# Stage order of the shared-expert work around the end of attention and through the second FFN, with two extra ScalarE waits

A Trainium2 kernel in raw Bass, reviewed for correctness before it was run.

## The reference

~~~python
import numpy as np
import jax
import jax.numpy as jnp
def _softmax(x, axis=-1):
    return jax.nn.softmax(x, axis=axis)
def _gelu(x):
    return jax.nn.gelu(x, approximate=True)
def _silu(x):
    return jax.nn.silu(x)
def _sigmoid(x):
    return jax.nn.sigmoid(x)
def _layernorm(x, axis=-1, eps=1e-05):
    m = jnp.mean(x, axis=axis, keepdims=True)
    v = jnp.var(x, axis=axis, keepdims=True)
    return (x - m) / jnp.sqrt(v + eps)
def _scatter_add(tgt, idx, src, axis=0):
    return tgt.at[idx].add(src)
def _segment_sum(src, seg, n):
    return jax.ops.segment_sum(src, seg, n)
kernel_name = 'mk_macaron_d1_jaxref_r8_3e8491'
def setup_inputs(seed: int=0):
    np.random.seed(seed)
    _w = jnp.asarray
    def _L0_attn_setup():
        import jax, jax.numpy as jnp
        import numpy as np
        TOPK = 32
        NEG = -1e+30
        def hadamard(x):
            d = x.shape[-1]
            shape = x.shape
            x = x.reshape(-1, d)
            h = 1
            while h < d:
                x = x.reshape(-1, d // (2 * h), 2, h)
                a, b = (x[:, :, 0, :], x[:, :, 1, :])
                x = jnp.stack([a + b, a - b], axis=2).reshape(-1, d)
                h *= 2
            return (x * d ** (-0.5)).reshape(shape)
        key = jax.random.key(seed)
        ks = jax.random.split(key, 8)
        D, S, B = (256, 256, 1)
        Hi, Di, H, hd = (16, 128, 16, 128)
        w = 0.02
        return {'x': jax.random.normal(ks[0], (B, S, D), jnp.float32), 'wq_idx': jax.random.normal(ks[1], (D, Hi * Di), jnp.float32) * w, 'wk_idx': jax.random.normal(ks[2], (D, Di), jnp.float32) * w, 'w_iw': jax.random.normal(ks[3], (D, Hi), jnp.float32) * w, 'wq': jax.random.normal(ks[4], (D, H * hd), jnp.float32) * w, 'wk': jax.random.normal(ks[5], (D, hd), jnp.float32) * w, 'wv': jax.random.normal(ks[6], (D, hd), jnp.float32) * w, 'wo': jax.random.normal(ks[7], (H * hd, D), jnp.float32) * w}
    _L0_attn_in = _L0_attn_setup()
    def _L0_ffn_setup():
        import jax, jax.numpy as jnp
        import numpy as np
        B, S, D = (4, 64, 256)
        E, K, H = (8, 2, 176)
        HS = 2 * 176
        ALPHA = 0.001
        W_SCALE = 0.02
        def _moe_forward(hidden_states, gate_w, w_gate, w_up, w_down, sw_gate, sw_up, sw_down):
            b, s, d = hidden_states.shape
            x = hidden_states.reshape(-1, d)
            T = x.shape[0]
            logits = x @ gate_w
            scores = jax.nn.softmax(logits, axis=-1)
            topk_w, topk_idx = jax.lax.top_k(scores, K)
            mask = jax.nn.one_hot(topk_idx, E, dtype=scores.dtype).sum(axis=1)
            ce = mask.mean(axis=0)
            Pi = scores.mean(axis=0)
            aux_loss = (Pi * ce * E).sum() * ALPHA
            comb = jnp.zeros((T, E), dtype=x.dtype)
            comb = comb.at[jnp.arange(T)[:, None], topk_idx].add(topk_w)
            g = jax.nn.silu(jnp.einsum('td,edh->teh', x, w_gate)) * jnp.einsum('td,edh->teh', x, w_up)
            routed = jnp.einsum('teh,ehd,te->td', g, w_down, comb)
            shared = jax.nn.silu(x @ sw_gate) * (x @ sw_up) @ sw_down
            out = (routed + shared).reshape(b, s, d)
            return (out, aux_loss)
        key = jax.random.key(seed)
        ks = jax.random.split(key, 8)
        rn = lambda k, sh: jax.random.normal(k, sh, dtype=jnp.float32)
        return {'hidden_states': rn(ks[0], (B, S, D)), 'gate_w': rn(ks[1], (D, E)) * W_SCALE, 'w_gate': rn(ks[2], (E, D, H)) * W_SCALE, 'w_up': rn(ks[3], (E, D, H)) * W_SCALE, 'w_down': rn(ks[4], (E, H, D)) * W_SCALE, 'sw_gate': rn(ks[5], (D, HS)) * W_SCALE, 'sw_up': rn(ks[6], (D, HS)) * W_SCALE, 'sw_down': rn(ks[7], (HS, D)) * W_SCALE}
    _L0_ffn_in = _L0_ffn_setup()
    _d = {'L0_attn_x': _L0_attn_in['x'], 'L0_attn_wq_idx': _L0_attn_in['wq_idx'], 'L0_attn_wk_idx': _L0_attn_in['wk_idx'], 'L0_attn_w_iw': _L0_attn_in['w_iw'], 'L0_attn_wq': _L0_attn_in['wq'], 'L0_attn_wk': _L0_attn_in['wk'], 'L0_attn_wv': _L0_attn_in['wv'], 'L0_attn_wo': _L0_attn_in['wo'], 'L0_ffn_gate_w': _L0_ffn_in['gate_w'], 'L0_ffn_w_gate': _L0_ffn_in['w_gate'], 'L0_ffn_w_up': _L0_ffn_in['w_up'], 'L0_ffn_w_down': _L0_ffn_in['w_down'], 'L0_ffn_sw_gate': _L0_ffn_in['sw_gate'], 'L0_ffn_sw_up': _L0_ffn_in['sw_up'], 'L0_ffn_sw_down': _L0_ffn_in['sw_down']}
    _x0 = _d['L0_attn_x']
    _d['L0_attn_x'] = jax.random.normal(jax.random.fold_in(jax.random.key(seed), 1), (8, 256, 256), dtype=_x0.dtype)
    del _x0
    return _d
def reference(L0_attn_x, L0_attn_wq_idx, L0_attn_wk_idx, L0_attn_w_iw, L0_attn_wq, L0_attn_wk, L0_attn_wv, L0_attn_wo, L0_ffn_gate_w, L0_ffn_w_gate, L0_ffn_w_up, L0_ffn_w_down, L0_ffn_sw_gate, L0_ffn_sw_up, L0_ffn_sw_down):
    def _L0_attn_ref(x, wq_idx, wk_idx, w_iw, wq, wk, wv, wo):
        import jax, jax.numpy as jnp
        import numpy as np
        TOPK = 32
        NEG = -1e+30
        def hadamard(x):
            d = x.shape[-1]
            shape = x.shape
            x = x.reshape(-1, d)
            h = 1
            while h < d:
                x = x.reshape(-1, d // (2 * h), 2, h)
                a, b = (x[:, :, 0, :], x[:, :, 1, :])
                x = jnp.stack([a + b, a - b], axis=2).reshape(-1, d)
                h *= 2
            return (x * d ** (-0.5)).reshape(shape)
        B, S, D = x.shape
        Di = wk_idx.shape[-1]
        Hi = w_iw.shape[-1]
        hd = wk.shape[-1]
        H = wq.shape[-1] // hd
        qi = hadamard((x @ wq_idx).reshape(B, S, Hi, Di))
        ki = hadamard(x @ wk_idx)
        iw = x @ w_iw
        logits = jax.nn.relu(jnp.einsum('bthd,bsd->bhts', qi, ki))
        I = jnp.einsum('bth,bhts->bts', iw, logits)
        t = jnp.arange(S)
        causal = t[None, :, None] >= t[None, None, :]
        I = jnp.where(causal, I, NEG)
        vals, idx = jax.lax.top_k(I, TOPK)
        valid = vals > NEG / 2
        q = (x @ wq).reshape(B, S, H, hd)
        k = x @ wk
        v = x @ wv
        gather = jax.vmap(lambda kk, ii: kk[ii])
        k_sel, v_sel = (gather(k, idx), gather(v, idx))
        scores = jnp.einsum('bthd,btkd->bhtk', q, k_sel) * hd ** (-0.5)
        scores = jnp.where(valid[:, None], scores, NEG)
        p = jax.nn.softmax(scores, axis=-1)
        o = jnp.einsum('bhtk,btkd->bthd', p, v_sel)
        return o.reshape(B, S, H * hd) @ wo
    def _L0_ffn_ref(hidden_states, gate_w, w_gate, w_up, w_down, sw_gate, sw_up, sw_down):
        import jax, jax.numpy as jnp
        import numpy as np
        B, S, D = (4, 64, 256)
        E, K, H = (8, 2, 176)
        HS = 2 * 176
        ALPHA = 0.001
        W_SCALE = 0.02
        def _moe_forward(hidden_states, gate_w, w_gate, w_up, w_down, sw_gate, sw_up, sw_down):
            b, s, d = hidden_states.shape
            x = hidden_states.reshape(-1, d)
            T = x.shape[0]
            logits = x @ gate_w
            scores = jax.nn.softmax(logits, axis=-1)
            topk_w, topk_idx = jax.lax.top_k(scores, K)
            mask = jax.nn.one_hot(topk_idx, E, dtype=scores.dtype).sum(axis=1)
            ce = mask.mean(axis=0)
            Pi = scores.mean(axis=0)
            aux_loss = (Pi * ce * E).sum() * ALPHA
            comb = jnp.zeros((T, E), dtype=x.dtype)
            comb = comb.at[jnp.arange(T)[:, None], topk_idx].add(topk_w)
            g = jax.nn.silu(jnp.einsum('td,edh->teh', x, w_gate)) * jnp.einsum('td,edh->teh', x, w_up)
            routed = jnp.einsum('teh,ehd,te->td', g, w_down, comb)
            shared = jax.nn.silu(x @ sw_gate) * (x @ sw_up) @ sw_down
            out = (routed + shared).reshape(b, s, d)
            return (out, aux_loss)
        out, _aux = _moe_forward(hidden_states, gate_w, w_gate, w_up, w_down, sw_gate, sw_up, sw_down)
        return out
    x = L0_attn_x
    x = x + 0.5 * _L0_ffn_ref(_layernorm(x, axis=-1), L0_ffn_gate_w, L0_ffn_w_gate, L0_ffn_w_up, L0_ffn_w_down, L0_ffn_sw_gate, L0_ffn_sw_up, L0_ffn_sw_down)
    x = x + _L0_attn_ref(_layernorm(x, axis=-1), L0_attn_wq_idx, L0_attn_wk_idx, L0_attn_w_iw, L0_attn_wq, L0_attn_wk, L0_attn_wv, L0_attn_wo)
    x = x + 0.5 * _L0_ffn_ref(_layernorm(x, axis=-1), L0_ffn_gate_w, L0_ffn_w_gate, L0_ffn_w_up, L0_ffn_w_down, L0_ffn_sw_gate, L0_ffn_sw_up, L0_ffn_sw_down)
    return x
_drawn_inputs = setup_inputs
def setup_inputs(seed=0):
    import zlib
    import numpy as np
    out = dict(_drawn_inputs(seed))
    spreads = {}
    factors = {'L0_attn_wq': 8.0,
     'L0_attn_wk': 8.0,
     'L0_ffn_gate_w': 8.0,
     'L0_ffn_w_gate': 8.0,
     'L0_ffn_w_up': 8.0,
     'L0_ffn_w_down': 8.0,
     'L0_ffn_sw_gate': 2.748,
     'L0_ffn_sw_up': 2.726,
     'L0_ffn_sw_down': 2.718}
    for name, (base, spread) in spreads.items():
        noise = np.random.default_rng([zlib.crc32(name.encode()), seed]).standard_normal(out[name].shape)
        drawn = base * np.exp(spread * noise) if base else spread * noise
        out[name] = jnp.asarray(drawn.astype(out[name].dtype))
    for name, factor in factors.items():
        out[name] = (out[name] * factor).astype(out[name].dtype)
    return out
~~~

## The kernel before

This version passed the check below.

Parts that the change does not touch are left out, as marked.

~~~python
import numpy as np
import concourse.bass as bass
import concourse.mybir as mybir
from collections import Counter
from contextlib import ExitStack
T = 2048
D = 256
DW = D + 2
NG = 4
GT = 512
NH = 16
NE = 8
HE = 176
NT = 39
NX = 7
BLOCK = 2432
PLACES = ([4608 + BLOCK * e for e in range(8)], [0, 2432, 4864, 8192, 10624, 13056, 16384, 18816])
ROOM = 2176
SPARE = NE * ROOM
CLEAR = 9
CLEARS = -(-(SPARE // 128 + 1) // CLEAR)
WHOLE = -(-(T - NE * 127) // 128)
BATCHES = (((0, 1), (2, 3)), ((0, 1), (2,), (3,)))
NEG = -1e30
MARK = -3e38
SCALE = float(128) ** -0.5
EPS = 1e-5
TILES = [(b, h, 384 * b + 128 * h, 128 * (h + 1)) for b in range(2) for h in range(2)]
APART = ((0, 0, 0), (1, 0, 0), (1, 0, 1))
def order():
    def bring(*names):
        return [("bring", q) for q in names]
    def split(eh, el, *names):
        return [("split", q, eh, el) for q in names]
    def high(*names):
        return [("hi", q, "act") for q in names]
    def low(*names):
        return [("lo", q, "dve") for q in names]
    def lifts(*names):
        return [("lift", q) for q in names if q[3]]
    def centre(key, g, at, *engines):
        k = 4 // len(engines)
        return [("centre", key, g, at, eng, k * i, k) for i, eng in enumerate(engines)]
    def part(n, q):
        return ("ex", n, q // 2, q % 2)
    def scatters(n, *groups):
        return [st for r in range(2) for g in groups for st in
                [("tag", n, g)] * r + [("scatter", n, i, r) for i in range(4 * g, 4 * g + 4)]]
    def marks(n, *groups):
        return [("mark", n, g, 0) for g in groups]
    def spread(n, g, r):
        return [("scatter", n, i, r) for i in range(4 * g, 4 * g + 4)]
    def shared(n, groups, fills, begun=0, between=lambda s, behind: ()):
        tasks = [(g, i) for g in groups for i in range(3)]
        for s in range(len(tasks) + 2):
# ... lines 56 to 72 left out
    def sparse(n, fills):
        for j in range(NT + 2):
# ... lines 75 to 84 left out
            yield from fills(j)
    def prefetch(n):
        return [("fetch", n, j) for j in range(NX - 1)]
    parts = [part(0, 2 * x_ + p) for p in range(2) for x_ in range(NE)]
    def part_of(what, *ks):
        return [(what, 0, (0, 1, 3)[k // 3], k % 3) for k in ks]
    yield from [("load", q) for q in ("x0", "x1", "gw", "ident", "iw")]
    yield from bring(("sh", 0, 0), ("sh", 0, 1)) + [("load", "row"), ("load", "upper")] + bring(("sh", 0, 2))
    yield from [("load", "x2"), ("load", "x3")] + bring(*parts)
    yield from [("warm", 30), ("tokens",)]
    yield from [("stats", "m0", 0, 4, 0), ("stats", "m0", 4, 4, 4), ("gates",), ("root", 0, 0, 8)]
    yield from high(("sh", 0, 0)) + [("moments", "m0", 0, 8, 0)] + centre("m0", 0, 0, "dve", "act") + centre("m0", 1, 4, "dve")
    yield from [("flip", "m0", 0, 4, 5), ("flip", "m0", 1, 6, 7)] + low(("sh", 0, 0)) + high(("sh", 0, 1))
    yield from [("logits", 0, 0, 1), ("blank", 0), ("zfill", 0)] + high(("sh", 0, 2)) + [("logits", 0, 1, 3)]
    yield from low(("sh", 0, 1), ("sh", 0, 2)) + [("gu", 0, 0, 0), ("stats", "m0", 12, 2, 12), ("means", 2)]
    yield from [("unturn", 0, 0, 1), ("unturn", 0, 1, 1), ("untwist", 0, 0, 1), ("pick", 0, 0), ("gv", 0, 0, 0)]
    yield from part_of("gu", 1) + part_of("tm", 0) + [("sel", 0, 0), ("shift", 0, 0)] + part_of("gu", 2) + [("squares", 2)]
    yield from part_of("tm", 1) + [("raise", 0, 0), ("stats", "m0", 14, 2, 14)]
    yield from [("count", 0, 0, 6), ("place", 0, 0, 6), ("choose", 0, 0)] + marks(0, 0, 1) + scatters(0, 0, 1)
    yield from [("root", 1, 8, 8)] + part_of("down", 0) + part_of("gu", 3) + [("moments", "m0", 8, 8, 8)]
    yield from part_of("tm", 2) + centre("m0", 3, 12, "dve", "act") + centre("m0", 2, 8, "dve", "act")
    yield from part_of("down", 1) + [("flip", "m0", 3, 6, 7)] + part_of("tm", 3) + high(parts[0])
    yield from [("flip", "m0", 2, 6, 7), ("logits", 0, 3, 1)] + low(parts[0]) + high(parts[1])
    yield from part_of("down", 2) + [("deposit", 0, 0), ("logits", 0, 2, 3)] + high(parts[2])
    yield from [("unturn", 0, 3, 6), ("unturn", 0, 2, 6), ("untwist", 0, 1, 6)]
    yield from high(parts[3]) + part_of("gu", 4) + [("pick", 0, 1)] + part_of("down", 3) + [("sel", 0, 1), ("shift", 0, 1)]
    yield from part_of("tm", 4) + [("raise", 0, 1), ("count", 0, 1, 6), ("place", 0, 1, 6), ("choose", 0, 1)] + marks(0, 2, 3)
    yield from spread(0, 2, 0) + spread(0, 3, 0) + [("tag", 0, 2)] + spread(0, 2, 1) + [("index", 0, 0), ("index", 0, 1)]
    yield from [("tag", 0, 3)] + spread(0, 3, 1) + high(*parts[4:6]) + part_of("gu", 5) + [("tables", 0), ("tail", 0)]
    yield from part_of("tm", 5) + part_of("down", 4) + high(*parts[6:9]) + low(*parts[1:3]) + part_of("gu", 6) + [("offs", 0, 7)]
    yield from low(parts[3]) + part_of("tm", 6) + part_of("down", 5) + [("deposit", 0, 1)] + high(*parts[9:12]) + low(parts[4])
    yield from part_of("gu", 7) + low(*parts[5:7]) + part_of("tm", 7) + part_of("down", 6) + high(*parts[12:16])
    yield from low(*parts[7:9]) + part_of("gu", 8) + low(*parts[9:11]) + lifts(*parts[8:10]) + part_of("tm", 8)
    yield from [("turn_x", 0, 0), ("turn_x", 0, 1)] + part_of("down", 7) + low(*parts[11:14]) + lifts(*parts[10:14])
    yield from part_of("down", 8) + [("deposit", 0, 3)] + prefetch(0)
    def fill2(j):
        names = [("sm", 1)] + [("wqi", k) for k in range(4)]
        late = [("sm", 0), ("wqi", 4), ("wqi", 5), ("wqi", 6)]
        if j >= 6 and j % 4 == 2:
# ... lines 124 to 154 left out
    yield from centre("a", 0, 0, "dve", "act") + [("gain", 0, 1, 0)]
    def fill3(s, late):
        if (s, late) == (0, 0):
            yield from bring(("wqi", 7))
# ... lines 159 to 332 left out
        yield from ahead_to(U + 2 if U < 32 else U + 3)
        if idx and u == 0:
            yield ("l", gi, 2)
        if U < len(pieces):
            yield from high(pieces[U])
        for k in {0: (1, 2), 11: ()}.get(U, (U + 2,)):
            if k < len(pieces):
                yield from bring(pieces[k])
        if U in (8, 9):
            yield from centre("a", 3, 12, "act", "act")[U - 8:U - 7]
        if u in (11, 12) and g < 2:
            yield from centre("q", g + 1, 4 * g + 4, "act", "act")[u - 11:u - 10]
        if u == 13 and g < 2:
            yield from begin_topk(g + 2)
        yield from third
    yield from [("gu", 1, 0, 0), ("wo", 61), ("pv", 62), ("flip_p", 63), ("gv", 1, 0, 0), ("wo", 62), ("pv", 63)]
    yield from [("gu", 1, 0, 1), ("wo", 63), ("gv", 1, 0, 1)]
    yield ("second",)
    yield from [("refill", x) for x in range(3, NE)] + [st for st in later if st]
    norm3 = centre("m1", 3, 12, "dve", "act")
    def between4(s, behind):
        if (s, behind) == (0, "gu"):
            yield from [(p, "m1", 12, 4, 12) for p in ("stats", "rough", "moments")] + norm3[:1]
        elif (s, behind) == (0, "tm"):
            yield from norm3[1:]
        elif (s, behind) == (1, "tm"):
            yield ("flip", "m1", 3, 6, 7)
        elif (s, behind) == (3, "gu"):
            yield from [("shift", 1, 2), ("raise", 1, 2), ("count", 1, 2, 7), ("place", 1, 2, 7), ("choose", 1, 2)] + marks(1, 3)
            yield from scatters(1, 3)
    def fill4(s, late):
        if (s, late) == (2, 0):
            yield from [("logits", 1, 3, 6), ("pick", 1, 2), ("sel", 1, 2)]
        elif (s, late) == (4, 0):
            yield ("tables", 1)
        elif (s, late) == (6, 0):
            yield ("offs", 1, 6)
        elif (s, late) == (9, 1):
            yield from prefetch(1) + [("turn_x", 1, 0), ("index", 1, 0)]
        elif (s, late) == (10, 1):
            yield from [("turn_x", 1, 1), ("index", 1, 1)]
    yield from shared(1, [0, 1, 2], fill4, 2, between4)
    def fill5(j):
        if j in (25, 26, 28, 29, 35, 36):
            yield ("read", 1, *divmod((25, 26, 28, 29, 35, 36).index(j), 2))
        elif j == 38:
            yield ("gu", 1, 3, 0)
        elif j == 39:
            yield from [("store", 0, 0), ("tm", 1, 3, 0)]
        if 28 <= j < NT:
            yield sums.pop(0)
    sums = [("sum", 1, g, *divmod(i, 4)) for g in range(2) for i in range(8)]
    yield from sparse(1, fill5)
    yield from [("read", 1, 3, 0), ("read", 1, 3, 1)] + sums + [("store", 1, 0), ("sum", 1, 2, 0), ("sum", 1, 2, 1), ("store", 2, 0)]
    def fill6(s, late):
        if (s, late) == (4, 0):
            yield from [("sum", 1, 3, 0), ("sum", 1, 3, 1)]
# ... lines 390 to 467 left out
def macaron_kernel(nc, x, cst_in, row_in, gw_in, wsh_in, wex_in, wqi_in, ws_in, wiw_in, wq_in, wo_in, out):
# ... lines 469 to 473 left out
    ALU = mybir.AluOpType
    ACT = mybir.ActivationFunctionType
    AX = mybir.AxisListType
# ... lines 477 to 479 left out
    with ctx:
        def sb(name, shape, dt=f32, stack=ctx):
            return stack.enter_context(nc.sbuf_tensor(name, shape, dt))
        def dram(name, shape, dt=f32):
            return nc.dram_tensor(name, shape, dt, kind="Internal").ap()
# ... lines 485 to 493 left out
        X = sb("X", [128, 16, D])
        with ExitStack() as fs:
            XN23 = sb("XN23", [128, 2, 4, DW], f32, fs)
        with ExitStack() as fs:
            RAW = sb("RAW", [128, 31232], f32, fs)
        RT = sb("RT", [128, 7168], f32r)
        RR = sb("RR", [128, 24064], f32r)
        R1 = RR[:, 0:21504]
        RAWT, RAWR = RAW[:, 0:7168], RAW[:, 7168:31232]
# ... lines 503 to 509 left out
        SEL = sb("SEL", [128, 16, NE], bf16)
        TOT = sb("TOT", [128, 4, NE], bf16)
        XI = sb("XI", [128, 2, 16], u32)
        IDX = sb("IDX", [128, 8], u32)
        TAGS = sb("TAGS", [128, 2, 16, 2])
# ... lines 515 to 517 left out
        PA = sb("PA", [128, 2816])
        ROW = sb("ROW", [128, 120])
# ... lines 520 to 522 left out
        PS = [ctx.enter_context(nc.psum_tensor(f"ps{i}", [128, 512], f32)) for i in range(8)]
        XG = [dram(f"xg{n}", [SPARE + 128, DW]) for n in range(2)]
        YR = [dram(f"yr{n}", [2 * T + 128 * NT, D]) for n in range(2)]
        KEPT = dram("kept", [NE, 128, BLOCK])
        XN = carve(PA, 0, (4, DW))
# ... lines 528 to 536 left out
        OFF, ROWS, CNTR = (PA[0:1, b + 40 * k:b + 40 * k + num].bitcast(i32) for k, num in enumerate((NT, NT, NE)))
        EPSC = PA[:, b + 88:b + 89]
# ... lines 539 to 543 left out
        class Work:
            def __init__(self, FA, RA):
                F = lambda o, *shape: carve(FA, o, shape)
# ... lines 547 to 556 left out
        with ExitStack() as fs:
            A = lambda name, shape, dt=f32: sb(name, shape, dt, fs)
            SP = A("SP", [128, 2, 2, 384])
            W = [PA[:, 2048:2816], A("W", [128, 768])]
            PTH = R1[:, 16384:17152].rearrange("p (h n) -> p h n", h=2)
            PTL = R1[:, 17152:17920].rearrange("p (h n) -> p h n", h=2)
            OH, OL = R1[:, 17920:18432], R1[:, 18432:18944]
            QIH = R1[:, 18944:19200].rearrange("p (b n) -> p b n", b=2)
            QIL = R1[:, 19200:19456].rearrange("p (b n) -> p b n", b=2)
            QH = R1[:, 19456:20480].rearrange("p (r b n) -> p r b n", r=4, b=2)
            QL = R1[:, 20480:21504].rearrange("p (r b n) -> p r b n", r=4, b=2)
            QF = A("QF", [128, 4, 2, 128])
            KF = A("KF", [128, 2, 128])
            KH, KL = A("KH", [128, GT], f32r), A("KL", [128, GT], f32r)
            VH, VL = A("VH", [128, 4, 128], f32r), A("VL", [128, 4, 128], f32r)
            M8 = A("M8", [128, 4, 8])
            NB, SM, RC = (A(q, [128, 2, 4]) for q in ("NB", "SM", "RC"))
            R = A("R", [128, 2, 384])
            with ExitStack() as gs:
                KIH, KIL = sb("KIH", [128, GT], f32r, gs), sb("KIL", [128, GT], f32r, gs)
                IW = sb("IW", [128, 4, NH], f32, gs)
            with ExitStack() as gs:
                K2 = sb("K2", [128, 4, DW], f32, gs)
            I, IM = PA[:, 0:768], PA[:, 768:1536]
            KIF, QIF = carve(PA, 1536, (2, 128)), carve(PA, 1792, (2, 128))
        with ExitStack() as fs:
            FA = sb("FA", [128, 4362], f32, fs)
            M1 = Work(FA, sb("RA", [128, 3072], f32r, fs))
        MOE = [M0, M1]
        BLANK = [stage[:].rearrange("p a b -> p (a b)")[:, 512:512 + DW], stage[:, 0, 0:DW]]
        IDLE = stage[:, 1, 2:256].bitcast(bf16)
        LT = [stage[0:2 * NE, 0, 0:GT], stage[0:2 * NE, 1, 256:256 + GT]]
        SHELF = [stage[:, 0, 0:512], stage[:, 1, 256:768]]
        NORMED = [XN, xn, XN23[:, 0], XN23[:, 1], carve(stage[:].rearrange("p a b -> p (a b)"), 0, (4, D)),
                  K2, carve(FA, 0, (4, DW))]
        BACK = [XN[:, :, 0:D], xn[:, :, 0:D]]
        BACK += [carve(a_, o, (4, D)) for a_, o in ((RAWT, 4608), (RAWT, 5632), (RAWR, 21504), (RAWR, 22528),
                                                    (RAWR, 0), (RAWR, 1024))]
        SLOTS = [(xh[:, k], xl[:, k]) for k in range(2)]
# ... lines 596 to 608 left out
        S = {q: ctx.enter_context(nc.semaphore(f"s_{q}")) for q in names}
# ... lines 610 to 638 left out
        PLAIN = sum(3 for g in range(NG) if plain_parts(0, g))
# ... lines 640 to 679 left out
        GU = [st for st in stages if st[0] == "gu"]
        UP = [("gv", *st[1:]) if st[1:] in APART else st for st in GU]
        TURNS = {}
# ... lines 683 to 685 left out
        LOGITS = {st[1:3]: st for st in stages if st[0] == "logits" and st[1] == 1}
        LOGITS.update({(0, g): st for st in stages if st[0] == "untwist" for g in BATCHES[0][st[2]]})
        WIDE = {st[2]: st for st in stages if st[0] == "logits" and st[1] == 0}
        LAST = [[st for st in stages if st[0] == "count" and st[1] == m][-1] for m in range(2)]
        OFFS = [st for st in stages if st[0] == "offs"]
        PLACED = {(st[1], g): at[st].get("place", 0) + 1 for st in stages if st[0] == "place" for g in BATCHES[st[1]][st[2]]}
        CENTRED = {}
# ... lines 693 to 695 left out
        MARKED = {st[1:]: at[st].get("mark", 0) + 1 for st in stages if st[0] == "mark"}
        WEIGHED = {(st[1], g): at[st].get("choose", 0) + 1 for st in stages if st[0] == "choose"
# ... lines 698 to 717 left out
        def _(e):
# ... lines 719 to 728 left out
            def split_x(w, o, h, key, g):
                H, L = SLOTS[slot(key, g)]
                return [(w[:, o + 128 * dc:o + 128 * dc + 128], w[:, h + o + 128 * dc:h + o + 128 * dc + 128],
                         H[:, dc, :], L[:, dc, :]) for dc in range(2)]
            def narrow(bank, key, g, w, k):
                H, L = SLOTS[slot(key, g)]
# ... lines 735 to 744 left out
            for st in stages:
# ... lines 746 to 765 left out
                elif kind == "logits" and a[0] == 0:
# ... lines 767 to 769 left out
                    H, L = SLOTS[slot("m0", g)]
# ... lines 771 to 792 left out
                elif kind == "count":
                    m, q, bank = a
                    groups = BATCHES[m][q]
                    o, num = 4 * groups[0], 4 * len(groups)
                    t.wait_ge(S["selected"], n.get("count", 0) + 1)
                    t.wait_ge(S["ones"], 1)
                    t.wait_ge(S["upperb"], 1)
# ... lines 800 to 824 left out
                elif kind == "down":
# ... lines 826 to 828 left out
                    GH, GL = MOE[m].GH, MOE[m].GL
                    if plain_parts(m, g):
                        t.wait_ge(*tm_done(n.get("down", 0)))
                    else:
                        t.wait_ge(S["gl"], n.get("down", 0) + 1 - PLAIN)
                        t.wait_ge(*lo_of(("dn", 0, i) if m == 0 else ("sh", 1, i)))
                    for c in range(4):
# ... lines 836 to 845 left out
                        ins = plain(y, GL[:, k3, sl], w[:, 512:768], False, i == 2)
                    ins.then_inc(S["down"], 1)
                elif kind == "turn_x":
                    m, j = a
# ... lines 850 to 856 left out
                elif kind == "hidden":
                    m, j = a
                    t.wait_ge(S["off"], m + 1)
                    regs[m, j] = e.value_load(OFF[0:1, j:j + 1], min_val=0, max_val=max(PLACES[m]))
                    t.wait_ge(*drained(("turn_x", m, j), j % 2))
                    if j == 0 and m == 0:
                        for x_ in range(NE):
# ... lines 864 to 870 left out
                    for dc in range(2):
                        H, L = (v[:, j % 3, 128 * dc:128 * dc + 128] for v in (MOE[m].XTH, MOE[m].XTL))
# ... lines 873 to 885 left out
                elif kind == "sink":
# ... lines 887 to 894 left out
                    H, L = MOE[m].GTH[:, j % 2, :], MOE[m].GTL[:, j % 2, :]
# ... lines 896 to 900 left out
                elif kind == "project":
# ... lines 902 to 907 left out
                    H, L = SLOTS[slot(key, g)]
# ... lines 909 to 947 left out
                elif kind == "l":
# ... lines 949 to 954 left out
                    F, H, L = (QF[:, h % 4], QH[:, h % 4], QL[:, h % 4]) if g < 2 else (QIF, QIH, QIL)
# ... lines 956 to 958 left out
                elif kind == "scores":
                    U = a[0]
# ... lines 961 to 964 left out
                    for i in range(2):
# ... lines 966 to 968 left out
                        free(1 + i)
                        products(1 + i, b, QF[:, h % 4], QH[:, h % 4], QL[:, h % 4], KF, KH, KL).then_inc(S["sc"], 1)
                elif kind == "flip_p":
                    U = a[0]
# ... lines 973 to 980 left out
                elif kind == "pv":
                    U = a[0]
                    g, u = divmod(U, 16)
                    b = u % 2
                    t.wait_ge(S["vl"], 2 * g + 2)
                    t.wait_ge(*drained(("flip_p", U), 3))
                    t.wait_ge(*drained(("flip_p", U), 4))
                    free(5)
                    o2 = PS[5][:, :].rearrange("p (h n) -> p h n", h=2)
                    three(o2[:, :, :], [(VH[:, 2 * b, :], VL[:, 2 * b, :], PTH[:, :, 0:256], PTL[:, :, 0:256])],
                          True, False)
                    three(o2[:, :, 128:256], [(VH[:, 2 * b + 1, :], VL[:, 2 * b + 1, :], PTH[:, :, 256:384],
                                               PTL[:, :, 256:384])], False, True).then_inc(S["ov"], 1)
                elif kind == "wo":
                    U = a[0]
                    g, u = divmod(U, 16)
                    j, b = divmod(u, 2)
                    bank = 6 + b
                    t.wait_ge(*drained(("pv", U), 5))
                    if j == 0:
                        free(bank)
                    for i in range(2):
                        h = 2 * j + i
                        t.wait_ge(*lo_of(("wo", h // 2)))
                        w = weight(("wo", h // 2))[2]
                        wh = w[:, 256 * (h % 2):256 * (h % 2) + 256]
# ... lines 1007 to 1015 left out
        def _(e):
# ... lines 1017 to 1019 left out
            for st in stages:
# ... lines 1021 to 1027 left out
                elif kind == "logits" and a[0] == 0:
                    m, g, bank = a
                    t.wait_ge(S["turnable"], n.get("logits", 0) + 1)
                    t.wait_ge(S["gate"], n.get("unturn", 0))
                    copy(LT[g % 2], PS[bank][0:2 * NE, :]).then_inc(S[f"bank{bank}"], 1)
# ... lines 1033 to 1037 left out
                elif kind == "centre" and a[3] == "act":
                    key, g, o, _, from_, num = a
                    t.wait_ge(S["rstd"], n["moments"])
                    t.wait_ge(S["xt"], n.get(("flipped", buffer(key, g)), 0))
                    if key == "a":
                        t.wait_ge(S["sct1"], 128)
                    elif key == "q":
                        t.wait_ge(S["lo_pool"], n[("lo", "pool")])
                        t.wait_ge(S["lo_dve"], n[("lo", "dve")])
                    elif (key, g) == ("m1", 1):
                        t.wait_ge(S["lgp"], 128)
# ... lines 1049 to 1057 left out
                elif kind in ("split", "hi") and a[1] == "act":
# ... lines 1059 to 1066 left out
                    high, _, raw = halves_of(name)
                    copy(high, raw).then_inc(S["hi_act"], 1)
                elif kind == "lift":
                    _, w, dst = weight(a[0])
# ... lines 1071 to 1075 left out
                elif kind == "root":
                    k, o, num = a
                    t.wait_ge(S["var"], n["stats"])
                    t.wait_ge(S["spread"], n.get("squares", 0))
                    e.activation(nt[:, o:o + num, 1], mv[:, o:o + num, 1], ACT.Sqrt, bias=EPSC).then_inc(S["rooted"], 1)
# ... lines 1081 to 1093 left out
                    for i in range(4):
                        ins = e.activation(M0.XS[i][:, 0:D], X[:, 4 * g + i, :], ACT.Square, scale=1.0 / 16,
                                           bias=nt[:, 4 * g + i, 2:3], accum_out=mv[:, 4 * g + i, 1:2])
                    ins.then_inc(S["spread"], 1)
                elif kind == "raise":
                    r = span(*a)
                    t.wait_ge(S["shifted"], n.get("raise", 0) + 1)
                    e.activation(EX[:, r, :], EX[:, r, :], ACT.Exp).then_inc(S["expd"], 1)
                    e.activation(m2[:, r], m2[:, r], ACT.Exp).then_inc(S["raised"], 1)
                elif kind == "tm":
                    m, g, i = a
                    s, c = task(st), n.get("tm", 0)
                    t.wait_ge(S["gu"], 2 * c + 1)
                    t.wait_ge(*tm_done(c - 2))
                    t.wait_ge(S["tg"], n.get("turn_g", 0))
                    t.wait_ge(S["idx"], n.get("sink", 0))
                    e.activation(MOE[m].SM[:, s % 2, :], PS[s % 2][:, :], ACT.Silu).then_inc(S[f"bank{s % 2}"], 1)
                elif kind == "gh":
                    m, g, i = a
                    s, c = task(st), n.get("gh", 0) + PLAIN
                    t.wait_ge(*tm_done(c))
                    t.wait_ge(S["down"], c - 2)
                    copy(MOE[m].GH[:, s % 3, :], MOE[m].TM[:, s % 2, :]).then_inc(S["gh"], 1)
                elif kind == "turn_x":
                    m, j = a
                    c = NT * m + j
                    t.wait_ge(S["tx"], c + 1)
                    t.wait_ge(S["hid"], c - 2)
                    if j < 2 and m:
                        t.wait_ge(S["down"], n["down"])
                    copy(MOE[m].XTH[:, j % 3, :], PS[j % 2][:, 0:256]).then_inc(S["xth"], 1)
                elif kind == "hidden":
                    m, j = a
                    c = NT * m + j
                    t.wait_ge(S["hid"], c + 1)
                    t.wait_ge(S["tg"], c - 1)
                    if j == 0:
                        t.wait_ge(*tm_done(n["tm"] - 1))
                    e.activation(MOE[m].S[:, j % 2, :], PS[2 + j % 2][:, 0:176], ACT.Silu).then_inc(S["sil"], 1)
                elif kind == "turn_g":
# ... lines 1134 to 1143 left out
                elif kind == "attention":
                    t.wait_ge(S["down"], n["down"])
                    t.wait_ge(S["kept"], 16 * NE)
                    t.wait_ge(S["gl"], n["gl"])
                    for k in range(4):
                        t.wait_ge(S[f"yst{k}"], 16 * len(range(k, NT, 4)))
# ... lines 1150 to 1152 left out
                elif kind == "project":
                    which, g = a
                    c = n.get("project", 0)
                    XF, XH = ((KIF, KIH), (KF, KH))[which]
                    t.wait_ge(S["kproj"], c + 1)
                    t.wait_ge(S["lgp"], 2 * n.get("l", 0) if which == 0 else 0)
                    t.wait_ge(S["sc"], 2 * n.get("scores", 0) if which == 1 else 0)
                    bank = banks(st)[0]
                    p2 = PS[bank][:, :].rearrange("p (b n) -> p b n", b=2)
# ... lines 1162 to 1171 left out
                elif kind in ("qi", "q"):
                    if kind == "qi":
# ... lines 1174 to 1176 left out
                        if g < 2:
                            F, H = QF[:, h % 4], QH[:, h % 4]
                            t.wait_ge(S["lgp"], 2 * (c - 3))
                        else:
                            F, H = QIF, QIH
                            t.wait_ge(S["lgp"], 2 * c)
                    else:
                        c = a[0]
                        h = c % 16
                        F, H = QF[:, h % 4], QH[:, h % 4]
                        t.wait_ge(S["qp"], c + 1)
                        t.wait_ge(S["lgp"], 58 + 2 * h if c < 4 else 0)
                        t.wait_ge(S["sc"], 4 * ((c - 4) // 2) + 3 + c % 2 if c >= 4 else 0)
                    p2 = PS[banks(st)[0]][:, :].rearrange("p (b z n) -> p b z n", b=2, z=2)
                    copy(F, p2[:, :, 0, :]).then_inc(S["qif" if kind == "qi" else "qf"], 1)
# ... lines 1192 to 1200 left out
                elif kind == "scores":
                    U = a[0]
# ... lines 1203 to 1211 left out
                elif kind == "flip_p":
                    U = a[0]
                    for i in range(2):
                        t.wait_ge(S["pt"], 2 * U + i + 1)
                        t.wait_ge(S["ov"], U)
                        copy(PTH[:, i, :], PS[3 + i][:, 0:384]).then_inc(S["pth"], 1)
                elif kind == "pv":
                    U = a[0]
                    t.wait_ge(S["ov"], U + 1)
                    t.wait_ge(S["y"], U)
                    copy(OH, PS[5][:, :]).then_inc(S["oh"], 1)
        @block.vector
        def _(e):
# ... lines 1225 to 1227 left out
            def then(ins):
                own[0] += 1
                ins.then_inc(S["dve"], 1)
                return own[0]
            def after(value):
                t.wait_ge(S["dve"], value)
            def tt(o, p, q, alu):
                return e.tensor_tensor(o, p, q, alu)
            def ts(o, i, p, q, o1, o2=ALU.bypass):
                return e.tensor_scalar(o, i, p, q, o1, o2) if q is not None else e.tensor_scalar(o, i, p, None, o1)
            for st in stages:
# ... lines 1239 to 1279 left out
                elif kind in ("rough", "moments"):
# ... lines 1281 to 1284 left out
                    if key == "m0":
                        t.wait_ge(S["var"], n["stats"])
                        t.wait_ge(S["spread"], n.get("squares", 0))
                        then(ts(va, mv[:, q, 1], EPS, None, ALU.add))
# ... lines 1289 to 1307 left out
                elif kind == "centre" and a[3] == "dve":
                    key, g, o, _, from_, num = a
                    t.wait_ge(S["rstd"], n["moments"])
                    t.wait_ge(S["xt"], n.get(("flipped", buffer(key, g)), 0))
                    if key == "a":
# ... lines 1313 to 1319 left out
                elif kind in ("split", "lo") and a[-1] == "dve":
                    name = a[0]
                    t.wait_ge(*hi_of(name))
                    if name[0] == "dn":
                        t.wait_ge(S["down"], PLAIN)
                    high, low, raw = halves_of(name)
                    tt(low, raw, f(high), ALU.subtract).then_inc(S["lo_dve"], 1)
                elif kind in ("flip", "half"):
                    key, g = a[0:2]
                    H, L = SLOTS[slot(key, g)]
# ... lines 1330 to 1341 left out
                elif kind == "logits" and a[0] == 1:
                    m, g, bank = a
                    t.wait_ge(S["gate"], n.get("logits", 0) + 1)
                    t.wait_ge(S["lgp"], 128)
                    t.wait_ge(S["bias"], 16)
# ... lines 1347 to 1387 left out
                elif kind == "place":
# ... lines 1389 to 1393 left out
                    ps = PS[bank]
                    t.wait_ge(S["cnt"], n.get("place", 0) + 1)
                    if m:
                        for g in range(4):
# ... lines 1398 to 1408 left out
                    ins.then_inc(S[f"bank{bank}"], 1)
                    t.wait_ge(*drained(("count",) + a, bank))
                    c1 = then(tt(T1[:, r, :], MS[:, r, :], O1[:, r, :], ALU.mult))
                    c2 = then(tt(T2[:, r, :], MS[:, r, :], O2[:, r, :], ALU.mult))
# ... lines 1413 to 1420 left out
                elif kind == "tables":
# ... lines 1422 to 1425 left out
                    flat = lambda v: v.rearrange("p k e -> p (k e)")
                    t.wait_ge(S["xi"], n["place"])
                    then(e.memset(CF[:, 0, :], 0.0))
                    c = then(ts(cut, cut, 7, None, ALU.logical_shift_right))
# ... lines 1430 to 1464 left out
                elif kind == "shift":
# ... lines 1466 to 1470 left out
                    after(c)
                    tt(EX[:, r, :], LG[:, r, :], across(m1), ALU.subtract).then_inc(S["shifted"], 1)
                elif kind == "choose":
                    m = a[0]
                    r = span(*a)
                    after(own[0])
                    t.wait_ge(S["xi"], n["place"])
                    if m:
                        for g in range(4):
                            t.wait_ge(S[f"sct{g}"], 128)
                    t.wait_ge(S["expd"], n.get("choose", 0) + 1)
                    c = then(e.tensor_reduce(k1[:, r], EX[:, r, :], AX.X, ALU.add))
                    after(c)
# ... lines 1484 to 1486 left out
                    after(c)
                    t.wait_ge(S["raised"], n.get("choose", 0) + 1)
                    tt(W2[:, 1, r], W2[:, 0, r], m2[:, r], ALU.mult).then_inc(S["weights"], 1)
                elif kind == "mark":
# ... lines 1491 to 1500 left out
                elif kind == "tm":
# ... lines 1502 to 1506 left out
                    if plain_parts(*GU[max(c - 2, 0)][1:3]):
                        t.wait_ge(S["down"], c - 1)
                    else:
                        t.wait_ge(S["gl"], c - 1 - PLAIN)
                    tt(MOE[m].TM[:, s % 2, :], MOE[m].SM[:, s % 2, :], PS[bank][:, :], ALU.mult).then_inc(
                        S[f"bank{bank}"], 1)
                elif kind == "gl":
                    m, g, i = a
                    s, c = task(st), n.get("gl", 0) + PLAIN
                    t.wait_ge(S["gh"], c + 1 - PLAIN)
                    t.wait_ge(S["sink"], n.get("sink", 0))
                    t.wait_ge(S["down"], c - 2)
                    tt(MOE[m].GL[:, s % 3, :], MOE[m].TM[:, s % 2, :], f(MOE[m].GH[:, s % 3, :]),
                       ALU.subtract).then_inc(S["gl"], 1)
                elif kind == "deposit":
                    m, g = a
                    t.wait_ge(S["down"], n["down"])
                    for b in range(2):
                        xs = X[:, 4 * g + 2 * b:4 * g + 2 * b + 2, :]
# ... lines 1526 to 1529 left out
                elif kind == "turn_x":
# ... lines 1531 to 1533 left out
                    if j < 2 and m:
                        t.wait_ge(S["down"], n["down"])
                    tt(MOE[m].XTL[:, j % 3, :], PS[j % 2][:, 0:256], f(MOE[m].XTH[:, j % 3, :]),
                       ALU.subtract).then_inc(S[f"bank{j % 2}"], 1)
                elif kind == "hidden":
# ... lines 1539 to 1543 left out
                    if j == 0:
                        t.wait_ge(*tm_done(n["tm"] - 1))
                    t.wait_ge(S[f"xs{j % NX}"], 16 * fetches(m, j))
                    w = MOE[m].XS[j % NX][:, D:D + 1]
# ... lines 1548 to 1574 left out
                elif kind == "attention":
                    t.wait_ge(S["down"], n["down"])
                    t.wait_ge(S["kept"], 16 * NE)
                    t.wait_ge(S["gth"], NT)
# ... lines 1579 to 1583 left out
                elif kind == "project":
                    which, g = a
                    c = n.get("project", 0)
                    XH, XL = ((KIH, KIL), (KH, KL))[which]
# ... lines 1588 to 1590 left out
                elif kind == "values":
                    c = n.get("values", 0)
                    for z in range(2):
# ... lines 1594 to 1597 left out
                        t.wait_ge(S[f"bank{3 + z}"], n.get(("bank", 3 + z), 0) + 1)
                        t.wait_ge(S["ov"], n.get("pv", 0))
                        e.tensor_copy(VH[:, 2 * z:2 * z + 2, :], rv).then_inc(S["vh"], 1)
                        t.wait_ge(S["vh"], 2 * c + z + 1)
# ... lines 1602 to 1610 left out
                elif kind in ("qi", "q"):
                    if kind == "qi":
                        g, h = a
                        H, L = (QH[:, h % 4], QL[:, h % 4]) if g < 2 else (QIH, QIL)
                        t.wait_ge(S["qih"], 16 * g + h + 1)
                    else:
                        H, L = QH[:, a[0] % 4], QL[:, a[0] % 4]
# ... lines 1618 to 1664 left out
                elif kind == "scores":
                    U = a[0]
                    g, u = divmod(U, 16)
                    b, k = u % 2, U % 2
                    for i in range(2):
                        t.wait_ge(S["sc"], 2 * U + i + 1)
                        t.wait_ge(S["pt"], 2 * U - 2)
                        t.wait_ge(S["exp"], U - 1)
# ... lines 1673 to 1680 left out
                elif kind == "scale":
                    U = a[0]
# ... lines 1683 to 1686 left out
                elif kind == "flip_p":
                    U = a[0]
# ... lines 1689 to 1692 left out
                elif kind == "pv":
                    U = a[0]
                    t.wait_ge(S["oh"], U + 1)
                    tt(OL, PS[5][:, :], f(OH), ALU.subtract).then_inc(S["bank5"], 1)
                elif kind == "wo" and a[0] % 16 >= 14:
                    U = a[0]
# ... lines 1699 to 1705 left out
        def _(e):
# ... lines 1707 to 1712 left out
            for st in stages:
# ... lines 1714 to 1777 left out
                elif kind == "attention":
                    t.wait_ge(S["down"], n["down"])
                    t.wait_ge(S["kept"], 16 * NE)
                elif kind == "second":
# ... lines 1782 to 1792 left out
                elif kind == "scale":
                    U = a[0]
# ... lines 1795 to 1803 left out
        def _(e):
# ... lines 1805 to 1814 left out
            for st in stages:
# ... lines 1816 to 1858 left out
                elif kind == "fetch":
# ... lines 1860 to 1869 left out
                    elif j > 4 and m:
                        t.wait_ge(S["gl"], n["gl"])
                    elif j > 4:
                        t.wait_ge(*tm_done(n["tm"] - 1))
                        t.wait_ge(S["down"], n["down"])
                    row = e.value_load(ROWS[0:1, j:j + 1], min_val=0, max_val=SPARE)
                    e.dma_start(MOE[m].XS[j % NX], XG[m][bass.ds(row, 128), :]).then_inc(S[f"xs{j % NX}"], 16)
# ... lines 1877 to 1899 left out
def kernel(**inputs):
# ... lines 1901 to 1905 left out
    def halves(w):
        return w.reshape(2, 128, w.shape[1]).transpose(1, 0, 2)
    def shared(w):
        w = _np.concatenate([w, _np.zeros((D, 32), w.dtype)], axis=1)
        return halves(w).reshape(128, 2, 3, 128).transpose(2, 0, 1, 3).reshape(3, 128, 256)
# ... lines 1911 to 1941 left out
    for name in arrays:
        arrays[name] = _np.ascontiguousarray(arrays[name])
        args.append(nc.dram_tensor(name, arrays[name].shape, _mybir.dt.from_np(arrays[name].dtype),
                                   kind="ExternalInput").ap())
    args.append(nc.dram_tensor("out_0", (T, D), _mybir.dt.float32, kind="ExternalOutput").ap())
# ... lines 1947 to 1950 left out
~~~

## The change

The change starts more of the second FFN's shared-expert work, tm 0, gh 0 and gl 0, inside the last attention steps, so that ScalarE and VectorE overlap there with TensorE instead of draining first. The generic `shared(1, [0, 1, 2], fill4, 2, between4)` sequence is replaced by a hand-written order of gu, gv, tm, gh, gl and down stages, with routing, normalisation and prefetch slotted between them. Task (1, 1, 0) gets its gate and up products issued separately. ScalarE now waits for all scores before it writes the second FFN's SM, and for all PV products before it writes GH, because those buffers reuse attention memory. In the first FFN, one down stage moves ahead of a flip.

~~~diff
--- before.py
+++ after.py
@@ -25,9 +25,9 @@
 MARK = -3e38
 SCALE = float(128) ** -0.5
 EPS = 1e-5
 TILES = [(b, h, 384 * b + 128 * h, 128 * (h + 1)) for b in range(2) for h in range(2)]
-APART = ((0, 0, 0), (1, 0, 0), (1, 0, 1))
+APART = ((0, 0, 0), (1, 0, 0), (1, 0, 1), (1, 1, 0))
 def order():
     def bring(*names):
         return [("bring", q) for q in names]
     def split(eh, el, *names):
@@ -103,10 +103,10 @@
     yield from [("count", 0, 0, 6), ("place", 0, 0, 6), ("choose", 0, 0)] + marks(0, 0, 1) + scatters(0, 0, 1)
     yield from [("root", 1, 8, 8)] + part_of("down", 0) + part_of("gu", 3) + [("moments", "m0", 8, 8, 8)]
     yield from part_of("tm", 2) + centre("m0", 3, 12, "dve", "act") + centre("m0", 2, 8, "dve", "act")
     yield from part_of("down", 1) + [("flip", "m0", 3, 6, 7)] + part_of("tm", 3) + high(parts[0])
-    yield from [("flip", "m0", 2, 6, 7), ("logits", 0, 3, 1)] + low(parts[0]) + high(parts[1])
-    yield from part_of("down", 2) + [("deposit", 0, 0), ("logits", 0, 2, 3)] + high(parts[2])
+    yield from part_of("down", 2) + [("flip", "m0", 2, 6, 7), ("logits", 0, 3, 1)] + low(parts[0]) + high(parts[1])
+    yield from [("deposit", 0, 0), ("logits", 0, 2, 3)] + high(parts[2])
     yield from [("unturn", 0, 3, 6), ("unturn", 0, 2, 6), ("untwist", 0, 1, 6)]
     yield from high(parts[3]) + part_of("gu", 4) + [("pick", 0, 1)] + part_of("down", 3) + [("sel", 0, 1), ("shift", 0, 1)]
     yield from part_of("tm", 4) + [("raise", 0, 1), ("count", 0, 1, 6), ("place", 0, 1, 6), ("choose", 0, 1)] + marks(0, 2, 3)
     yield from spread(0, 2, 0) + spread(0, 3, 0) + [("tag", 0, 2)] + spread(0, 2, 1) + [("index", 0, 0), ("index", 0, 1)]
@@ -344,35 +344,33 @@
             yield from centre("q", g + 1, 4 * g + 4, "act", "act")[u - 11:u - 10]
         if u == 13 and g < 2:
             yield from begin_topk(g + 2)
         yield from third
-    yield from [("gu", 1, 0, 0), ("wo", 61), ("pv", 62), ("flip_p", 63), ("gv", 1, 0, 0), ("wo", 62), ("pv", 63)]
-    yield from [("gu", 1, 0, 1), ("wo", 63), ("gv", 1, 0, 1)]
+    def task_of(what, *ks):
+        return [(what, 1, k // 3, k % 3) for k in ks]
+    yield from task_of("gu", 0) + [("wo", 61), ("pv", 62), ("flip_p", 63)] + task_of("gv", 0) + task_of("tm", 0)
+    yield from [("wo", 62), ("pv", 63)] + task_of("gu", 1) + task_of("gh", 0) + task_of("gl", 0) + [("wo", 63)]
     yield ("second",)
     yield from [("refill", x) for x in range(3, NE)] + [st for st in later if st]
-    norm3 = centre("m1", 3, 12, "dve", "act")
-    def between4(s, behind):
-        if (s, behind) == (0, "gu"):
-            yield from [(p, "m1", 12, 4, 12) for p in ("stats", "rough", "moments")] + norm3[:1]
-        elif (s, behind) == (0, "tm"):
-            yield from norm3[1:]
-        elif (s, behind) == (1, "tm"):
-            yield ("flip", "m1", 3, 6, 7)
-        elif (s, behind) == (3, "gu"):
-            yield from [("shift", 1, 2), ("raise", 1, 2), ("count", 1, 2, 7), ("place", 1, 2, 7), ("choose", 1, 2)] + marks(1, 3)
-            yield from scatters(1, 3)
-    def fill4(s, late):
-        if (s, late) == (2, 0):
-            yield from [("logits", 1, 3, 6), ("pick", 1, 2), ("sel", 1, 2)]
-        elif (s, late) == (4, 0):
+    yield from task_of("gv", 1) + [("stats", "m1", 12, 4, 12)] + task_of("gu", 2) + task_of("tm", 1)
+    yield from [("rough", "m1", 12, 4, 12), ("moments", "m1", 12, 4, 12)] + task_of("gh", 1) + task_of("down", 0)
+    yield from centre("m1", 3, 12, "dve", "act") + task_of("gu", 3) + [("flip", "m1", 3, 6, 7)] + task_of("gv", 3)
+    yield from task_of("tm", 2) + task_of("gl", 1) + [("logits", 1, 3, 6)] + task_of("tm", 3)
+    yield from task_of("gh", 2) + task_of("gl", 2) + [("pick", 1, 2), ("sel", 1, 2)] + task_of("gh", 3) + task_of("down", 1)
+    yield from task_of("gu", 4) + [("shift", 1, 2), ("raise", 1, 2), ("count", 1, 2, 7), ("place", 1, 2, 7), ("choose", 1, 2)]
+    yield from marks(1, 3) + scatters(1, 3) + task_of("tm", 4) + task_of("gl", 3) + task_of("gh", 4) + task_of("down", 2)
+    yield ("deposit", 1, 0)
+    for k in range(5, 9):
+        yield from task_of("gu", k) + task_of("tm", k) + task_of("gl", k - 1) + task_of("gh", k)
+        if k == 5:
             yield ("tables", 1)
-        elif (s, late) == (6, 0):
+        yield from task_of("down", k - 2)
+        if k == 5:
             yield ("offs", 1, 6)
-        elif (s, late) == (9, 1):
-            yield from prefetch(1) + [("turn_x", 1, 0), ("index", 1, 0)]
-        elif (s, late) == (10, 1):
-            yield from [("turn_x", 1, 1), ("index", 1, 1)]
-    yield from shared(1, [0, 1, 2], fill4, 2, between4)
+    yield ("deposit", 1, 1)
+    yield from prefetch(1) + [("turn_x", 1, 0), ("index", 1, 0)]
+    yield from task_of("gl", 8) + task_of("down", 7) + [("turn_x", 1, 1), ("index", 1, 1)] + task_of("down", 8)
+    yield ("deposit", 1, 2)
     def fill5(j):
         if j in (25, 26, 28, 29, 35, 36):
             yield ("read", 1, *divmod((25, 26, 28, 29, 35, 36).index(j), 2))
         elif j == 38:
@@ -1105,15 +1103,19 @@
                     s, c = task(st), n.get("tm", 0)
                     t.wait_ge(S["gu"], 2 * c + 1)
                     t.wait_ge(*tm_done(c - 2))
                     t.wait_ge(S["tg"], n.get("turn_g", 0))
+                    if m:
+                        t.wait_ge(S["sc"], 128)
                     t.wait_ge(S["idx"], n.get("sink", 0))
                     e.activation(MOE[m].SM[:, s % 2, :], PS[s % 2][:, :], ACT.Silu).then_inc(S[f"bank{s % 2}"], 1)
                 elif kind == "gh":
                     m, g, i = a
                     s, c = task(st), n.get("gh", 0) + PLAIN
                     t.wait_ge(*tm_done(c))
                     t.wait_ge(S["down"], c - 2)
+                    if m:
+                        t.wait_ge(S["ov"], 64)
                     copy(MOE[m].GH[:, s % 3, :], MOE[m].TM[:, s % 2, :]).then_inc(S["gh"], 1)
                 elif kind == "turn_x":
                     m, j = a
                     c = NT * m + j
~~~

## The check

The check is the build for the chip, then a run in the instruction-level simulator with its race detector on. The run must end, and the outputs must be finite and agree with the reference within bounds. The ways it can end:

A. it passes
B. a data race: two accesses to the same memory (SBUF, PSUM or DRAM) that nothing orders, a PSUM bank conflict among them
C. a semaphore race: a wait that different increments can meet, or an increment or clear that is not ordered with a wait and can change what the wait sees
D. deadlock or hang: instructions wait on each other for ever, whether the build finds the cycle, the simulator stops, or the run times out
E. NaN or inf turns up in an output or on the way
F. wrong values: finite, but they differ from the reference by more than the check allows
G. a read of memory that was never written or still holds another tile's data, or an access out of bounds
H. the build refuses the kernel: no space, an operand or instruction that the hardware rules do not allow, or a check of the builder such as low-precision accumulation
I. the chip stops the program with an error

## The review, before the run

**Early start beside attention.** M1's `FA` and `RA` reuse the attention allocation. By declared sizes, a plausible layout puts SM and TM over QF, KF, KH and KL, and GH over KL, VH and VL.
- ScalarE's tm now waits `S["sc"], 128` (64 units × 2), and gh waits `S["ov"], 64` (64 units × 1). Both totals are reached exactly.
- VectorE's tm 0 follows its own scores and flip_p work for unit 63, and also waits for gv 0, which TensorE issues after flip_p 63.
- No cycle found: ScalarE runs tm 0, pv 63, gh 0; TensorE runs gv 0, wo 62, pv 63, gu 1, wo 63.

**`S["gu"]` counts.** tm c needs 2c+1 and then presumably 2c+2. No gu k+1 is issued before gv k (0,0,1,1,2,3,3,4…), so adding (1, 1, 0) to `APART` is consistent.

**SM, TM, GH and GL rings.**
- tm c needs gl c-2. VectorE's order tm 2, gl 1, tm 3, gl 2, tm 4, gl 3 satisfies it.
- gh c needs down c-3: gh 3 follows down 0, gh 4 follows down 1, gh 5 follows down 2. Safe.

**First FFN.** down 2 moves before the flip of group 2. `deposit 0 0` still comes before down 3. Safe.

**Down accumulators.** One group's down output is 4 × 256 fp32 columns, which is two whole banks.
- Gate uses `PS[s % 2]`, and up appears to use banks 2 and 3.
- logits, count, flip and offs use 6 and 7. `("offs", 1, 6)` runs while group 1 is accumulating, so down cannot be there.
- That leaves banks 4 and 5 for every group.

The order must therefore be down 3, 4, 5, then `deposit 1 1`, then down 6. The new loop `for k in range(5, 9)` issues `task_of("down", k - 2)`, which is down 3, 4, 5 and 6. Only after the loop comes `yield ("deposit", 1, 1)`. down 6 is (1, 2, 0), the first contribution of group 2.

`free(bank)` is not shown. It appears to count drains that precede the stage in the list. On that reading, down 6 waits only for drains through `deposit 1 0` and restarts the accumulation over group 1's undrained sum.

The deposit waits `t.wait_ge(S["down"], n["down"])`, so it reads after down 6. down 7 then writes the same banks:
- Its visible wait is gl 7, and VectorE runs gl 7 before the deposit.
- The intervening turn_x 0 on TensorE appears to need only XS[0] and bank 0.

Nothing visible orders the deposit's PSUM read against down 7's write. The PSUM page of the Trainium skill says TensorE and VectorE on one bank and quadrant at once is a collision. The numbers would be wrong as well, since group 1 would receive group 2's first partial.

If `free` instead demanded the later deposit, this would be a deadlock: the deposit waits for down 6.

**Prefetch into overlaid memory.** `prefetch(1)` now precedes gl 8. Fetch 5 waits `S["gl"], n["gl"]`, which covers only gl 7.
- 4362 = 5·258 + 1024 + 1024 + 1024 suggests that XS[5] lies over TM or SM.
- If TM comes first, XS[5] covers TM[0], which task 8 uses and gh 8 and gl 8 still read.
- This is a second unordered DMA write, less certain because the carve offsets are hidden.

**turn_x 0 before down 7.** It waits for downs through 6. Task 6 owned ring slot 0, and XTH[0] and XTH[1] would fit in 512 columns. For XTH, probably safe.

**Numerics, shapes and space.** No dtype, allocation or operand changes.

The least trusted place is `("deposit", 1, 1)` after down 6. A race detector should report it before the outputs are compared.

A 8%, B 68%, C 2%, D 6%, E 1%, F 11%, G 2%, H 2%, I 0%

Forecast: B

## The result

The version failed with a data race.

~~~text
PsumBankConflict: PSUM bank conflict (core 0): PE WRITE(ps4) and the earlier DVE READ(ps4) both use PSUM bank 4, partitions 0-31, and nothing orders them: the earlier instruction is DVE instruction #2092 and engine PE is only synchronized with DVE instructions through #2091. Two engines may not access one 2048-byte PSUM bank within the same 32-partition quadrant at the same time, reads included and whether or not their bytes overlap (here partitions 0-127 on DVE and 0-127 on PE): the bank is one single-ported RAM per partition and the hardware does not arbitrate. On trn2 the NEFF runs to completion and NRT reports TRAINIUM_NC_ERROR_TYPE_PSUM_COLLISION (NRT_EXEC_COMPLETED_WITH_ERR, code 1004), a colliding read can return corrupted data and a colliding Activation or DVE write is mostly dropped; measured for every pairing of a PE write, an Activation read or write and a DVE read or write in one block, clean across quadrants and across banks. Order the two with a semaphore wait, or put them on different banks. (neuron-cc's scheduler fences such pairs, in a pass concourse does not run; Tile serializes the accesses to each PSUM bank.)
Prior Instruction I-17235 : DVE TensorScalarPtr wait:S[s_down]>=19 out=[dt.float32@X_set+1024:[[4096, 128], [1, 512]]] in=[dt.float32@ps4_set:[[512, 128], [1, 512]], 0.5, dt.float32@X_set+1024:[[4096, 128], [1, 512]]] op0=AluOpType.mult reverse0=False op1=AluOpType.add reverse1=False apply_transpose=False is_tensor_scalar_addr=False is_scalar_tensor_tensor=True is_tensor_tensor_scan=False negate_second_output=False  update:S[s_xres]++1
Current Instruction I-7948 :  PE Matmult wait:S[s_gl]>=11 out=[dt.float32@ps4_set:[[512, 128], [1, 256]]] in=[dt.float32r@RT_set+2048:[[7168, 128], [1, 256]], dt.float32r@RA_set+512:[[3072, 128], [1, 128]]] start_tensor_calc=False stop_tensor_calc=False tile_size=(128, 128) tile_position=(0, 0) 
~~~

## The repair

A later version passed the same check. Against the failing version:

~~~diff
--- before.py
+++ after.py
@@ -360,22 +360,22 @@
     yield from marks(1, 3) + scatters(1, 3) + task_of("tm", 4) + task_of("gl", 3) + task_of("gh", 4) + task_of("down", 2)
     yield ("deposit", 1, 0)
     for k in range(5, 9):
         yield from task_of("gu", k) + task_of("tm", k) + task_of("gl", k - 1) + task_of("gh", k)
         if k == 5:
             yield ("tables", 1)
         yield from task_of("down", k - 2)
         if k == 5:
             yield ("offs", 1, 6)
-    yield ("deposit", 1, 1)
-    yield from prefetch(1) + [("turn_x", 1, 0), ("index", 1, 0)]
-    yield from task_of("gl", 8) + task_of("down", 7) + [("turn_x", 1, 1), ("index", 1, 1)] + task_of("down", 8)
-    yield ("deposit", 1, 2)
+        elif k == 7:
+            yield ("deposit", 1, 1)
+    yield from task_of("gl", 8) + prefetch(1) + task_of("down", 7) + [("turn_x", 1, 0), ("index", 1, 0)]
+    yield from task_of("down", 8) + [("turn_x", 1, 1), ("index", 1, 1), ("deposit", 1, 2)]
     def fill5(j):
         if j in (25, 26, 28, 29, 35, 36):
             yield ("read", 1, *divmod((25, 26, 28, 29, 35, 36).index(j), 2))
         elif j == 38:
             yield ("gu", 1, 3, 0)
         elif j == 39:
             yield from [("store", 0, 0), ("tm", 1, 3, 0)]
         if 28 <= j < NT:
             yield sums.pop(0)
~~~

## Why

The fault is where `("deposit", 1, 1)` stands. In `for k in range(5, 9)` each trip yields `task_of("down", k - 2)`, which is down 3, 4, 5 and 6. By `(what, 1, k // 3, k % 3)`, tasks 3 to 5 belong to group 1, and task 6 is (1, 2, 0), the first of group 2. Only after the loop comes `yield ("deposit", 1, 1)`. Group 0 shows the intended order: its deposit follows down 2 and precedes down 3.

The tool's numbers fit this place.

- **The DVE read.** It writes `X_set+1024`. A row tile of X is 256 elements, so 1024 is tile 4, which is `4 * g + 2 * b` with g = 1 and b = 0. This is a deposit of group 1, reading bank 4.
- **Its wait.** `S[s_down]>=19` comes from `t.wait_ge(S["down"], n["down"])`. Seven downs of the second FFN (0 to 6) precede it in the list. Twelve in the first FFN, three per group, would give 19.
- **The PE write.** Its wait is `S[s_gl]>=11`, from `n.get("down", 0) + 1 - PLAIN`. For down 7 that is 19 + 1 - PLAIN, which gives 11 if PLAIN is 9, three plain groups of three. The operand `RA_set+512` also fits ring slot 7 % 3 = 1 of a 512-column buffer.

VectorE runs gl 7 in the k = 8 trip, and the deposit is its next listed work. So gl 7 is most likely #2091 and the deposit's first instruction is #2092. TensorE waits for gl 7, which tells it nothing about the deposit. It then writes bank 4 for down 7 while the read may be in flight.

A second error lies at the same place. The deposit must wait for down 6, and down 7's output shows that group 2 uses bank 4 too. Down 6 has therefore changed that bank before group 1 is read, and group 1's result would be wrong with no overlap in time (not run). Whether down 6 overwrote or added depends on lines that are left out.

The lines that remove the fault are `elif k == 7:` with `yield ("deposit", 1, 1)`. They put the deposit after down 5 and before down 6. Its wait then stops at down 5, the last task of group 1. Down 7 is also behind it, because gl 7 now follows the deposit on VectorE. Down 6's visible data wait is for gl 6, which still precedes the deposit, so it must wait for the drain itself. That is presumably `free(bank)` in hidden lines, and the later version passing the race check supports it. This is a cure of both errors, since the values agreed as well.

The other repair lines do not bear on the reported conflict. `task_of("gl", 8)` now precedes `prefetch(1)`, so the fetch wait `t.wait_ge(S["gl"], n["gl"])` also covers gl 8. If XS[5] lies over TM[0], that closes a second hazard, but the carve offsets are hidden and the failing run ended at the bank conflict without reporting it (not run). The moves of the two `turn_x` and `index` stages, and of `("deposit", 1, 2)`, which still follows down 8, have no visible part in it. Moving the deposit alone was not run.

## On a chip

Yes. The PSUM page of the Trainium skill says that a TensorE write and a VectorE read overlapping on one bank and quadrant raise a collision error and can return wrong data to the reader. By the code's wait on all seven downs and the message's shared bank, group 1's sum would also be spoilt by down 6 whatever the timing (not run).

## The review in hindsight

The review was right in cause, place and letter. The deciding step was expanding `task_of("down", k - 2)` into down 3, 4, 5 and 6 and setting the deposit after it. It then asked what holds down 7 back, and found that its visible wait is gl 7, which VectorE runs before the deposit. The message's `S[s_gl]>=11` and its #2091 against #2092 match that.

Placing the accumulators in banks 4 and 5 by elimination was an inference, and `ps4` in the message bears it out for bank 4. It kept two readings of the hidden `free(bank)` open: a wait on earlier drains only, or a wait on the later deposit and so a deadlock. The run reached down 7 after the deposit's read, which excludes the second.

The suspicion about `prefetch(1)` ahead of gl 8 stays unproved, as the review marked it. The repair does reorder those stages, but no run isolates them.

## What to carry to other kernels

When a generic pipeline is unrolled into a hand-written stage list, write out which stage numbers each trip yields and mark the trip that crosses into the next group. The drain of an accumulator must stand between the last write of its group and the first write of the next group to use the same columns of that bank. A wait computed from a count of earlier stages changes meaning when a stage moves: here the deposit's wait came to include the next group's first down stage. For each TensorE write to a reused bank, check that its wait covers the bank's last reader and not only the producer of its operand.
